# A change to a kernel

A Trainium2 kernel in raw Bass. Each change is traced through the code before it is run; then its result is given, and at the end why.

## The inputs

The reference program's inputs, by name, type and shape:

~~~text
x: float32 [1250, 512]
src: int32 [21250]
dst: int32 [21250]
L0_gnn_eps: float32 []
L0_gnn_W1: float32 [512, 1024]
L0_gnn_b1: float32 [1024]
L0_gnn_g1: float32 [1024]
L0_gnn_be1: float32 [1024]
L0_gnn_W2: float32 [1024, 512]
L0_gnn_b2: float32 [512]
L0_gnn_g2: float32 [512]
L0_gnn_be2: float32 [512]
L1_gnn_W1: float32 [512, 256]
L1_gnn_b1: float32 [256]
L1_gnn_W2: float32 [256, 512]
L1_gnn_b2: float32 [512]
~~~

## The kernel

This version passes the check below. Parts that the changes do not touch are left out, as marked.

~~~python
from contextlib import ExitStack
import concourse.bass as bass
from concourse import mybir
from concourse.alu_op_type import AluOpType as ALU
F32 = mybir.dt.float32
F32R = mybir.dt.float32r
BF16 = mybir.dt.bfloat16
I32 = mybir.dt.int32
ACT = mybir.ActivationFunctionType
AX_X = mybir.AxisListType.X
P = 128
EPS = 1e-5
BANK = 512
def cdiv(a, b):
    return -(-a // b)
def gnn_kernel(nc, x, src, dst, eps, w1, b1, g1, be1, w2, b2, g2, be2, lw1, lb1, lw2, lb2, out, a_spill):
    N, D = x.shape
    (E,) = src.shape
    H = w1.shape[1]
    L = lw1.shape[1]
    NT = cdiv(N, P)
    rows = [min(P, N - P * k) for k in range(NT)]
    DT, HT, LT = D // P, H // P, L // P
    WIN = 10
    NW = N // WIN
    RUN = 2 * P
    WG = 5
    NG = NW // WG
    KEYS = NT * WIN
    GCOLS = WG * KEYS
    ER = NW
    EC = E // ER
    assert N % WIN == 0 and NW % WG == 0 and E % ER == 0 and GCOLS <= BANK and NW <= P
    CH = [(0, 250), (250, 750), (750, 1250)]
    CHG = [5, 15, 25]
    assert CH[-1][1] == N and all(g * WG * WIN == c[1] for g, c in zip(CHG, CH))
    last_order = [1, 2, 0]
    BT = HT + DT
    BIG = 4096.0
    ctx = ExitStack()
    with ctx:
        def sem(name):
            return ctx.enter_context(nc.semaphore(name))
        base = cdiv(nc.sbuf_base, 64) * 64
        KB = 1024
# ... lines 46 to 48 left out
        R_W = R_W1S + DT * H * 4
        assert R_W >= R_H0 + 2 * DT * N * 4
        R_HOT = R_W + 32 * KB
        R_MISC = R_HOT + 2 * cdiv(N * 4, 64) * 64
        cursor = [R_MISC]
        def at(name, shape, dt, offset):
            return nc.alloc_sbuf_tensor_at(name, shape, dt, offset=offset)
        def misc(name, shape, dt):
            n = 4 if dt != BF16 else 2
            for s in shape[1:]:
                n *= s
            o = cursor[0]
            cursor[0] += cdiv(n, 32) * 32
            return at(name, shape, dt, o)
        xs = at("xs", [P, NT, D], F32, R_X)
        w1s = at("w1s", [P, DT, H], F32, R_W1S)
# ... lines 65 to 67 left out
        AT = at("AT", [P, NT, N], F32R, R_AT)
        h0h = [at(f"h0h{c}", [P, DT, c1 - c0], F32R, R_H0 + 2 * DT * c0 * 4) for c, (c0, c1) in enumerate(CH)]
        h0l = [at(f"h0l{c}", [P, DT, c1 - c0], F32R, R_H0 + DT * (c0 + c1) * 4) for c, (c0, c1) in enumerate(CH)]
        wh = at("wh", [P, HT, DT * P], F32R, R_W)
# ... lines 72 to 84 left out
        A = [at("A0", [P, 8, N], F32R, R_X2), at("A1", [P, NT - 8, N], F32R, R_AT)]
# ... lines 86 to 89 left out
        nodes = at("nodes", [P, N], F32, R_H0)
# ... lines 91 to 93 left out
        gen_0 = at("gen_0", [P, BANK], BF16, R_H0 + 10 * KB)
        TMP = [R_W]
        def tmp(name, shape, dt):
            o = TMP[0]
            TMP[0] += cdiv(shape[1] * 4, 32) * 32
            return at(name, shape, dt, o)
        dst_i = tmp("dst_i", [P, EC], I32)
        src_i = tmp("src_i", [P, EC], I32)
        dst_f = tmp("dst_f", [P, EC + 1], F32)
# ... lines 103 to 105 left out
        after = tmp("after", [P, NW], F32)
        below = tmp("below", [P, NW], F32)
        edge_row = tmp("edge_row", [P, NW], F32)
        less = tmp("less", [P, EC], F32)
        lo_n = tmp("lo_n", [P, 3], F32)
# ... lines 111 to 122 left out
        n_out = tmp("n_out", [P, 1], F32)
        par_r = tmp("par_r", [P, P], F32)
        ident = misc("ident", [P, P], F32)
# ... lines 126 to 128 left out
        win_col = misc("win_col", [P, 1], F32)
        ones = misc("ones", [P, 1], F32)
        one_r = misc("one_r", [1, P], F32R)
        flag = misc("flag", [1, 1], I32)
        eps_in = misc("eps_in", [P, 1], F32)
        eps1 = misc("eps1", [P, 1], F32)
        diag = misc("diag", [P, P], F32)
        epsc = misc("epsc", [P, 1], F32)
        par = misc("par", [P, 3 * BT], F32)
# ... lines 138 to 160 left out
        ps = ctx.enter_context(nc.psum_tensor("ps", [P, 8, BANK], F32))
        dst_in, prev_in, src_in, eps_in_s, par_in, lb1_in, b2_in = (
            sem(n) for n in ("dst_in", "prev_in", "src_in", "eps_in_s", "par_in", "lb1_in", "b2_in"))
        x_in, x_in2, w1_in, w2_in, lw_in, x_again = (sem(n) for n in ("x_in", "x_in2", "w1_in", "w2_in", "lw_in", "x_again"))
        stored = sem("stored")
        spilled = [sem(f"spilled{i}") for i in range(len(stage))]
        A_in = [sem(f"A_in{i}") for i in range(cdiv(NT, 2))]
        prev_set, const, ident_set = sem("prev_set"), sem("const"), sem("ident_set")
        dve = sem("dve")
        pool = sem("pool")
        rowsel, rowed, start_set, run_d_in, run_s_in = (
            sem(n) for n in ("rowsel", "rowed", "start_set", "run_d_in", "run_s_in"))
        keys_set, keys_T, counted, flag_set, par_T, par_set, diag_set = (
            sem(n) for n in ("keys_set", "keys_T", "counted", "flag_set", "par_T", "par_set", "diag_set"))
        xh_set, xl_set, w1h_set, w1l_set = (sem(n) for n in ("xh_set", "xl_set", "w1h_set", "w1l_set"))
        hot, built, AT_set = sem("hot"), sem("built"), sem("AT_set")
        gen_hot, gen_used, gen_sum, gen_copied = (
            sem(n) for n in ("gen_hot", "gen_used", "gen_sum", "gen_copied"))
        h0_sum, h0h_set, h0l_set = sem("h0_sum"), sem("h0h_set"), sem("h0l_set")
# ... lines 180 to 190 left out
        y_sum, ln2_mean, ln2_var, ln2_std, ln2_aff, out_even, out_odd = (
            sem(n) for n in ("y_sum", "ln2_mean", "ln2_var", "ln2_std", "ln2_aff", "out_even", "out_odd"))
        full = P * (N // P)
        def zbank(t, n):
            return 2 + 3 * (t % 2) + n
        def a1(part, kt):
            return part[kt // (HT // 2)][:, kt % (HT // 2), :]
        def a_rows(k):
            return A[0][:, k, :] if k < 8 else A[1][:, k - 8, :]
        AQ = cdiv(N, BANK)
        NJ = NT * AQ
        JT = 6
        assert NJ % JT == 0 and NJ // JT <= HT // 2 + 1 and NJ % len(stage) == 0
        VB = cdiv(LT * N, BANK)
# ... lines 205 to 215 left out
        def v_needed(k):
            return 1 + max(v_order.index(f // BANK) for m in range(LT)
                           for f in (m * N + P * k, m * N + P * k + rows[k] - 1))
        def part_cols(j):
            q = j % AQ
            return q * BANK, min(N, (q + 1) * BANK)
        def part_out(j):
            c0, c1 = part_cols(j)
            r = rows[j // AQ]
            return stage[j % len(stage)][0:r, 0:c1 - c0], ps[0:r, j % 2, 0:c1 - c0]
        NI = len(CH) * DT
# ... lines 227 to 237 left out
        def _(sp):
            sp.dma_start(dst_i[0:ER, :], dst.rearrange("(p f) -> p f", p=ER)).then_inc(dst_in, 16)
            sp.wait_ge(prev_set, 1)
            with nc.allow_non_contiguous_dma("one column of the edge rows"):
                sp.dma_start(prev_i[1:ER, :], dst.rearrange("(p f) -> p f", p=ER)[0:ER - 1, EC - 1:EC]
                             ).then_inc(prev_in, 16)
            sp.dma_start(src_i[0:ER, :], src.rearrange("(p f) -> p f", p=ER)).then_inc(src_in, 16)
            sp.dma_start(lb1r[:, :], lb1.rearrange("(o d) -> o d", o=1)).then_inc(lb1_in, 16)
            sp.wait_ge(run_d_in, 16)
            half = NT // 2
            sp.dma_start(xs[:, 0:half, :], x[0:half * P, :].rearrange("(t p) d -> p t d", p=P)).then_inc(x_in, 16)
            sp.dma_start(xs[:, half:NT - 1, :], x[half * P:full, :].rearrange("(t p) d -> p t d", p=P)
                         ).then_inc(x_in2, 16)
            sp.dma_start(xs[0:rows[-1], NT - 1, :], x[full:N, :]).then_inc(x_in2, 16)
            sp.dma_start(w1s[:, :, :], w1.rearrange("(k p) n -> p k n", p=P)).then_inc(w1_in, 16)
            sp.dma_start(b2_all[:, :], lb2.rearrange("(o d) -> o d", o=1).broadcast_to([P, D])).then_inc(b2_in, 16)
            sp.wait_ge(h0_sum, NI)
            sp.dma_start(w2s[:, :, :], w2.rearrange("(k p) n -> p k n", p=P)).then_inc(w2_in, 16)
            for j in range(NJ):
                sp.wait_ge((A_act, A_dve)[j % 2], j // 2 + 1)
                kd = j // AQ
                c0, c1 = part_cols(j)
                sp.dma_start(a_spill[P * kd:P * kd + rows[kd], c0:c1], part_out(j)[0]
                             ).then_inc(spilled[j % len(stage)], 16)
            sp.wait_ge(z_sum, HT)
            sp.dma_start(lws[:, :, :], lw1.rearrange("(k p) n -> p k n", p=P)).then_inc(lw_in, 16)
            sp.dma_start(lw2s[:, :, :], lw2.rearrange("(k p) n -> p k n", p=P)).then_inc(lw_in, 16)
            for i in range(len(stage)):
                sp.wait_ge(spilled[i], 16 * (NJ // len(stage)))
            sp.wait_ge(w2h_set, HT)
            sp.wait_ge(w2l_set, HT)
            sp.dma_start(xs[:, 0:NT - 1, :], x[0:full, :].rearrange("(t p) d -> p t d", p=P)).then_inc(x_again, 16)
            sp.dma_start(xs[0:rows[-1], NT - 1, :], x[full:N, :]).then_inc(x_again, 16)
            sp.wait_ge(a1_first_used, 1)
            for i, k in enumerate(range(0, NT, 2)):
                if k == 8:
                    sp.wait_ge(z_part, len(CH))
                if rows[k + 1] == P:
                    sp.dma_start(A[0][:, k:k + 2, :].bitcast(F32), a_spill[P * k:P * k + 2 * P, :].rearrange(
                        "(t p) n -> p t n", p=P)).then_inc(A_in[i], 16)
                else:
                    sp.dma_start(a_rows(k).bitcast(F32), a_spill[P * k:P * k + P, :]).then_inc(A_in[i], 16)
                    sp.dma_start(a_rows(k + 1)[0:rows[k + 1], :].bitcast(F32), a_spill[P * k + P:N, :]).then_inc(A_in[i], 16)
            for k in range(NT):
                sp.wait_ge((out_even, out_odd)[k % 2], k // 2 + 1)
                sp.dma_start(out[P * k:P * k + rows[k], :], xs[0:rows[k], k, :]).then_inc(stored, 16)
            sp.wait_ge(stored, 16 * NT)
            sp.wait_ge(src_in, 16)
        @block.gpsimd
        def _(pl):
            n = [0]
            def link(ins):
                n[0] += 1
                ins.then_inc(pool, 1)
                pl.wait_ge(pool, n[0])
            nc.gpsimd.memset(prev_i[:, :], -1).then_inc(prev_set, 1)
            nc.gpsimd.iota(win_row[:, :], pattern=[[WIN, NW]], base=0, channel_multiplier=0,
                           allow_small_or_imprecise_dtypes=True).then_inc(const, 1)
            nc.gpsimd.iota(win_col[:, :], pattern=[[0, 1]], base=0, channel_multiplier=WIN,
                           allow_small_or_imprecise_dtypes=True).then_inc(const, 1)
            nc.gpsimd.memset(dst_f[:, EC:EC + 1], float(EC)).then_inc(const, 1)
            nc.gpsimd.memset(ones[:, :], 1.0).then_inc(const, 1)
            nc.gpsimd.iota(iota2[:, :, :], pattern=[[1, P], [0, 2]], base=0, channel_multiplier=0,
                           allow_small_or_imprecise_dtypes=True).then_inc(const, 1)
            link(nc.gpsimd.memset(ident[:, :], 0.0))
            nc.gpsimd.affine_select(out=ident[:, :], in_=ident[:, :], compare_op=ALU.not_equal, fill=1.0,
                                    base=0, pattern=[[-1, P]], channel_multiplier=1).then_inc(ident_set, 1)
            nc.gpsimd.memset(epsc[:, :], EPS).then_inc(const, 1)
            nc.gpsimd.memset(one_r[:, :].bitcast(F32), 1.0).then_inc(const, 1)
            pl.wait_ge(start_set, 1)
            nc.gpsimd.indirect_dma_start(run_d[0:NW, :], None, dst.rearrange("(e o) -> e o", o=1),
                                         bass.IndirectOffsetOnAxis(ap=start_i[0:NW, :], axis=0)).then_inc(run_d_in, 16)
            nc.gpsimd.indirect_dma_start(run_s[0:NW, :], None, src.rearrange("(e o) -> e o", o=1),
                                         bass.IndirectOffsetOnAxis(ap=start_i[0:NW, :], axis=0)).then_inc(run_s_in, 16)
            nc.gpsimd.iota(nodes[:, :], pattern=[[1, N]], base=0, channel_multiplier=0,
                           allow_small_or_imprecise_dtypes=True).then_inc(const, 1)
            nc.gpsimd.memset(gen_0[:, :], 0.0).then_inc(const, 1)
            for k in range(NT):
                pl.wait_ge(xh_set, k + 1)
                nc.gpsimd.tensor_tensor(xl[0:rows[k], k, :], xs[0:rows[k], k, :],
                                        xh[0:rows[k], k, :].bitcast(F32), ALU.subtract).then_inc(xl_set, 1)
            pl.wait_ge(w1h_set, 1)
            for d in range(DT):
                nc.gpsimd.tensor_tensor(wl[:, :, d * P:d * P + P], w1s[:, d, :].rearrange("p (m c) -> p m c", c=P),
                                        wh[:, :, d * P:d * P + P].bitcast(F32), ALU.subtract).then_inc(w1l_set, 1)
            pl.wait_ge(h0_sum, NI)
            for k in range(NT):
                own = AT[0:rows[k], k, P * k:P * k + rows[k]]
                nc.gpsimd.tensor_tensor(own, own.bitcast(F32), ident[0:rows[k], 0:rows[k]], ALU.add
                                        ).then_inc(loops_set, 1)
            for t in range(HT):
                pl.wait_ge(w2h_set, t + 1)
                nc.gpsimd.tensor_tensor(wl[:, t, :], w2s[:, t, :], wh[:, t, :].bitcast(F32),
                                        ALU.subtract).then_inc(w2l_set, 1)
                if t < HT - 1:
                    pl.wait_ge(a1h_set, t + 1)
                    nc.gpsimd.tensor_tensor(a1(a1l, t), a32[t % 2][:, :], a1(a1h, t).bitcast(F32),
                                            ALU.subtract).then_inc(a1l_set, 1)
            pl.wait_ge(lwh_set, 3)
            nc.gpsimd.tensor_tensor(lw1l[:, :, :], lws[:, :, :], lw1h[:, :, :].bitcast(F32),
                                    ALU.subtract).then_inc(lwl_set, 1)
# ... lines 339 to 342 left out
            def u_low(k):
                pl.wait_ge(uh_set, k + 1)
                nc.gpsimd.tensor_tensor(ul[0:rows[k], k, :], u32[0:rows[k], k % 2, :],
                                        uh[0:rows[k], k, :].bitcast(F32), ALU.subtract).then_inc(ul_set, 1)
            for k in range(NT):
                u_low(k)
            for k in range(0, NT, 2):
                pl.wait_ge(ln2_aff, k + 1)
                r = rows[k]
                nc.gpsimd.tensor_scalar(xs[0:r, k, :], xs[0:r, k, :], ln_r[0:r, k, 0:1], ln_r[0:r, k, 1:2],
                                        ALU.mult, ALU.add).then_inc(out_even, 1)
        @block.scalar
        def _(act):
            for r, (v, t) in enumerate(((b1, HT), (g1, HT), (be1, HT), (b2, DT), (g2, DT), (be2, DT))):
                r0 = r * HT if r < 3 else 3 * HT + (r - 3) * DT
                act.dma_start(par_r[r0:r0 + t, :], v.rearrange("(t p) -> t p", p=P)).then_inc(par_in, 16)
            act.dma_start(eps_in[:, :], eps.rearrange("(o d) -> o d", o=1).broadcast_to([P, 1])).then_inc(eps_in_s, 16)
            for k in range(NT):
                if k == 0:
                    act.wait_ge(x_in, 16)
                if k == NT // 2:
                    act.wait_ge(x_in2, 32)
                nc.scalar.activation(xh[0:rows[k], k, :], xs[0:rows[k], k, :], ACT.Copy).then_inc(xh_set, 1)
            def group_out(g):
                act.wait_ge(built, g + 1)
                nc.scalar.activation(
                    AT[:, :, g * WG * WIN:(g + 1) * WG * WIN].rearrange("p k (w d) -> p k w d", w=WG),
                    ps[:, g % 2, 0:GCOLS].rearrange("p (w k d) -> p k w d", w=WG, k=NT), ACT.Copy
                ).then_inc(AT_set, 1)
            def h0_high(i):
                c, d = divmod(i, DT)
                c0, c1 = CH[c]
                act.wait_ge(h0_sum, i + 1)
                if i == NI - DT:
                    act.wait_ge(w1l_set, DT)
                nc.scalar.activation(h0h[c][:, d, :], ps[:, 2 + i % 6, 0:c1 - c0], ACT.Copy).then_inc(h0h_set, 1)
            act.wait_ge(flag_set, 1)
            bad = act.value_load(flag[0:1, 0:1], min_val=0, max_val=1)
            with act.If(bad == 0):
                for g in range(NG):
                    group_out(g)
                    if g == 8:
                        act.wait_ge(w1_in, 16)
                        nc.scalar.activation(wh[:, :, :].rearrange("p m (k c) -> p k m c", c=P),
                                             w1s[:, :, :].rearrange("p k (m c) -> p k m c", c=P),
                                             ACT.Copy).then_inc(w1h_set, 1)
                    for i in items_after[g]:
                        h0_high(i)
            with act.Else():
                act.wait_ge(AT_set, NG)
                act.wait_ge(w1_in, 16)
                nc.scalar.activation(wh[:, :, :].rearrange("p m (k c) -> p k m c", c=P),
                                     w1s[:, :, :].rearrange("p k (m c) -> p k m c", c=P),
                                     ACT.Copy).then_inc(w1h_set, 1)
                for i in range(NI - DT):
                    h0_high(i)
            for i in range(NI - DT, NI):
# ... lines 400 to 416 left out
            def w2_high(t):
                act.wait_ge(z_sum, t + 1)
                if t == 0:
                    act.wait_ge(w2_in, 16)
                nc.scalar.activation(wh[:, t, :], w2s[:, t, :], ACT.Copy).then_inc(w2h_set, 1)
            def A_out(j):
                act.wait_ge(A_T, j + 1)
                if j >= len(stage):
                    act.wait_ge(spilled[j % len(stage)], 16 * (j // len(stage)))
                o, i = part_out(j)
                nc.scalar.activation(o, i, ACT.Copy).then_inc(A_act, 1)
# ... lines 428 to 455 left out
            def ln_root(k):
                act.wait_ge(ln_var, k + 1)
                r = rows[k]
                nc.scalar.activation(ln_std[0:r, k:k + 1], ln_mv[0:r, k, 1:2], ACT.Sqrt,
                                     bias=epsc[0:r, :]).then_inc(ln_std_s, 1)
            def ln_apply(k):
                act.wait_ge(ln_aff, k + 1)
                r = rows[k]
                nc.scalar.activation(xs[0:r, k, :], xs[0:r, k, :], ACT.Identity, bias=ln_r[0:r, k, 1:2],
                                     scale=ln_r[0:r, k, 0:1]).then_inc(x1_set, 1)
            def xt_high(k):
                r = rows[k]
                act.wait_ge(x1_T, k + 1)
                if k == 0:
                    act.wait_ge(lwl_set, 3)
                if k >= 2:
                    act.wait_ge(u_sum, k - 1)
                nc.scalar.activation(xth[:, k % 2, :].rearrange("p (d c) -> p d c", c=P)[:, :, 0:r],
                                     ps[:, 1, :].rearrange("p (d c) -> p d c", c=P)[:, :, 0:r],
                                     ACT.Copy).then_inc(xth_set, 1)
            def u_relu(k):
                r = rows[k]
                act.wait_ge(u_sum, k + 1)
                if k >= 2:
                    act.wait_ge(ul_set, k - 1)
                nc.scalar.activation(u32[0:r, k % 2, :], ps[0:r, 2, 0:L], ACT.Relu).then_inc(u32_set, 1)
                act.wait_ge(u32_set, k + 1)
                nc.scalar.activation(uh[0:r, k, :], u32[0:r, k % 2, :], ACT.Copy).then_inc(uh_set, 1)
# ... lines 484 to 498 left out
            def ln2_root(k):
                act.wait_ge(ln2_mean, k + 1)
                if k == 0:
                    act.wait_ge(ul_set, NT)
                    act.wait_ge(u_sum, NT)
                r = rows[k]
                nc.scalar.activation(sq[k % 2][0:r, :], xs[0:r, k, :], ACT.Square, bias=ln_m[0:r, k, 1:2],
                                     accum_out=ln_q[0:r, k:k + 1]).then_inc(ln2_var, 1)
                act.wait_ge(ln2_var, k + 1)
                nc.scalar.activation(ln_std[0:r, k:k + 1], ln_q[0:r, k:k + 1], ACT.Sqrt,
                                     bias=epsc[0:r, :], scale=1.0 / D).then_inc(ln2_std, 1)
            def ln2_apply(k):
                act.wait_ge(ln2_aff, k + 1)
                r = rows[k]
                nc.scalar.activation(xs[0:r, k, :], xs[0:r, k, :], ACT.Identity, bias=ln_r[0:r, k, 1:2],
                                     scale=ln_r[0:r, k, 0:1]).then_inc(out_odd, 1)
# ... lines 515 to 520 left out
        def _(v):
            n = [0]
            def link(ins):
                n[0] += 1
                ins.then_inc(dve, 1)
                v.wait_ge(dve, n[0])
            v.wait_ge(dst_in, 16)
            v.wait_ge(const, 3)
            link(nc.vector.tensor_copy(dst_f[0:ER, 0:EC], dst_i[0:ER, :]))
            v.wait_ge(prev_in, 16)
# ... lines 531 to 533 left out
            nc.vector.tensor_tensor(edge_row[0:ER, :], after[0:ER, :], below[0:ER, :],
                                    ALU.subtract).then_inc(rowsel, 1)
            v.wait_ge(rowed, 1)
            link(nc.vector.tensor_scalar(less[0:NW, :], ps[0:NW, 2, 0:EC], win_col[0:NW, 0:1], 0.0, ALU.is_lt,
                                         ALU.add, accum_out=lo_n[0:NW, 0:1]))
            link(nc.vector.tensor_tensor(lo_n[0:NW, 1:2], lo_n[0:NW, 0:1], ps[0:NW, 2, EC:EC + 1], ALU.add))
            link(nc.vector.tensor_scalar(lo_n[0:NW, 2:3], lo_n[0:NW, 1:2], float(E - RUN), 0.0, ALU.min, ALU.max))
            nc.vector.tensor_copy(start_i[0:NW, :], lo_n[0:NW, 2:3]).then_inc(start_set, 1)
            v.wait_ge(eps_in_s, 16)
            v.wait_ge(ident_set, 1)
            link(nc.vector.tensor_scalar(eps1[:, :], eps_in[:, :], 1.0, None, ALU.add))
            nc.vector.tensor_scalar(diag[:, :], ident[:, :], eps1[:, 0:1], None, ALU.mult).then_inc(diag_set, 1)
            v.wait_ge(par_T, 1)
            nc.vector.tensor_copy(par[:, :], ps[:, 4, 0:3 * BT]).then_inc(par_set, 1)
            v.wait_ge(run_d_in, 16)
            link(nc.vector.tensor_scalar(off[0:NW, :], run_d[0:NW, :], win_col[0:NW, 0:1], None, ALU.subtract))
            nc.vector.tensor_scalar(over[0:NW, :], off[0:NW, :], float(WIN), BIG, ALU.is_ge, ALU.mult).then_inc(dve, 1)
            n[0] += 1
            link(nc.vector.tensor_scalar(under[0:NW, :], off[0:NW, :], 0.0, BIG, ALU.is_lt, ALU.mult))
# ... lines 553 to 555 left out
            v.wait_ge(run_s_in, 16)
            nc.vector.tensor_scalar(hi_i[0:NW, :], run_s[0:NW, :], 7, None, ALU.logical_shift_right).then_inc(dve, 1)
            nc.vector.tensor_scalar(lo_i[0:NW, :], run_s[0:NW, :], P - 1, None, ALU.bitwise_and).then_inc(dve, 1)
            n[0] += 2
            v.wait_ge(dve, n[0] - 1)
            nc.vector.scalar_tensor_tensor(out=key[0:NW, :], in0=hi_i[0:NW, :], scalar=float(WIN),
                                           in1=key0[0:NW, :], op0=ALU.mult, op1=ALU.add).then_inc(keys_set, 1)
            v.wait_ge(dve, n[0])
            nc.vector.tensor_copy(lo_f[0:NW, :], lo_i[0:NW, :]).then_inc(keys_set, 1)
            v.wait_ge(keys_T, 1)
            q = ps[:, 3, 0:4 * NW].rearrange("p (a c w) -> p a w c", a=2, c=2)
            link(nc.vector.tensor_copy(keyT[:, :, :], q[:, 0]))
            link(nc.vector.tensor_copy(loT[:, :, :], q[:, 1]))
            v.wait_ge(counted, 1)
            nc.vector.tensor_scalar(flag[0:1, :], ps[0:1, 5, 0:1], BIG * (NW * RUN - E), None,
                                    ALU.not_equal).then_inc(flag_set, 1)
            def one_hots(g):
                if g >= 2:
                    v.wait_ge(built, g - 1)
                w = slice(g * WG, (g + 1) * WG)
                nc.vector.tensor_tensor(
                    hot_s[g % 2][:, :, :, :], iota2[:, None, :, :].broadcast_to([P, WG, P, 2]),
                    loT[:, w, None, :].broadcast_to([P, WG, P, 2]), ALU.is_equal).then_inc(hot, 1)
                nc.vector.tensor_tensor(
                    hot_k[g % 2][:, :, :, :], iota2[:, None, 0:KEYS, :].broadcast_to([P, WG, KEYS, 2]),
                    keyT[:, w, None, :].broadcast_to([P, WG, KEYS, 2]), ALU.is_equal).then_inc(hot, 1)
            def h0_low(i):
                c, d = divmod(i, DT)
                c0, c1 = CH[c]
                v.wait_ge(h0h_set, i + 1)
                nc.vector.tensor_tensor(h0l[c][:, d, :], ps[:, 2 + i % 6, 0:c1 - c0],
                                        h0h[c][:, d, :].bitcast(F32), ALU.subtract).then_inc(h0l_set, 1)
            EARLY = 2
            for g in range(EARLY):
# ... lines 590 to 650 left out
            def A_out(j):
                v.wait_ge(A_T, j + 1)
                if j >= len(stage):
                    v.wait_ge(spilled[j % len(stage)], 16 * (j // len(stage)))
                o, i = part_out(j)
                nc.vector.tensor_copy(o, i).then_inc(A_dve, 1)
            v.wait_ge(loops_set, NT)
            def degree(k):
                nc.vector.tensor_reduce(deg1[:, k:k + 1], AT[:, k, :].bitcast(F32), AX_X, ALU.add).then_inc(deg_set, 1)
# ... lines 660 to 673 left out
            def ln_stats(k):
                r = rows[k]
                v.wait_ge(h2_T, k + 1)
                link(nc.vector.scalar_tensor_tensor(out=xs[0:r, k, :], in0=xs[0:r, k, :], scalar=2.0,
                                                    in1=ps[0:r, 0, :], op0=ALU.mult, op1=ALU.add))
                link(nc.vector.bn_stats(ln_s[0:r, k, :], xs[0:r, k, :]))
                nc.vector.bn_aggr(ln_mv[0:r, k, :], ln_s[0:r, k, :]).then_inc(ln_var, 1)
            def ln_scale(k, root, done):
                r = rows[k]
                v.wait_ge(root, k + 1)
                link(nc.vector.reciprocal(ln_r[0:r, k, 0:1], ln_std[0:r, k:k + 1]))
                nc.vector.scalar_tensor_tensor(out=ln_r[0:r, k, 1:2], in0=ln_mv[0:r, k, 0:1], scalar=-1.0,
                                               in1=ln_r[0:r, k, 0:1], op0=ALU.mult, op1=ALU.mult).then_inc(done, 1)
            def xt_low(k):
                r = rows[k]
                v.wait_ge(xth_set, k + 1)
                nc.vector.tensor_tensor(xtl[:, k % 2, :].rearrange("p (d c) -> p d c", c=P)[:, :, 0:r],
                                        ps[:, 1, :].rearrange("p (d c) -> p d c", c=P)[:, :, 0:r],
                                        xth[:, k % 2, :].rearrange("p (d c) -> p d c", c=P)[:, :, 0:r].bitcast(F32),
                                        ALU.subtract).then_inc(xtl_set, 1)
# ... lines 694 to 700 left out
            def base(k):
                r = rows[k]
                v.wait_ge(x1_T, k + 1)
                nc.vector.scalar_tensor_tensor(out=xs[0:r, k, :], in0=b2_all[0:r, :], scalar=deg1[0:r, k:k + 1],
                                               in1=xs[0:r, k, :], op0=ALU.mult, op1=ALU.add).then_inc(base_set, 1)
# ... lines 706 to 714 left out
            def ln2_sum(k):
                r = rows[k]
                v.wait_ge(y_sum, k + 1)
                link(nc.vector.tensor_tensor_reduce(out=xs[0:r, k, :], in0=ps[0:r, k % V0, :], in1=xs[0:r, k, :],
                                                    scale=1.0, scalar=0.0, op0=ALU.add, op1=ALU.add,
                                                    accum_out=ln_m[0:r, k, 0:1]))
                nc.vector.tensor_scalar(ln_m[0:r, k, 1:2], ln_m[0:r, k, 0:1], -1.0 / D, None,
                                        ALU.mult).then_inc(ln2_mean, 1)
            def ln2_scale(k):
                r = rows[k]
                v.wait_ge(ln2_std, k + 1)
                link(nc.vector.reciprocal(ln_r[0:r, k, 0:1], ln_std[0:r, k:k + 1]))
                nc.vector.tensor_tensor(ln_r[0:r, k, 1:2], ln_m[0:r, k, 1:2], ln_r[0:r, k, 0:1],
                                        ALU.mult).then_inc(ln2_aff, 1)
# ... lines 729 to 735 left out
        def _(pe):
            mm = nc.tensor.matmul
            pe.wait_ge(rowsel, 1)
            mm(ps[0:NW, 2, 0:EC], edge_row[0:ER, :], dst_f[0:ER, 0:EC], start=True, stop=True)
            mm(ps[0:NW, 2, EC:EC + 1], below[0:ER, :], dst_f[0:ER, EC:EC + 1], start=True, stop=True).then_inc(rowed, 1)
            pe.wait_ge(ident_set, 1)
            pe.wait_ge(par_in, 6 * 16)
            nc.tensor.transpose(ps[:, 4, 0:3 * BT], par_r[0:3 * BT, :], ident[0:3 * BT, 0:3 * BT]).then_inc(par_T, 1)
            pe.wait_ge(keys_set, 2)
            for a, s in enumerate((key, lo_f)):
                for c in range(2):
                    o = (2 * a + c) * NW
                    last = nc.tensor.transpose(ps[:, 3, o:o + NW], s[0:NW, c * P:c * P + P], ident[0:NW, 0:NW])
            last.then_inc(keys_T, 1)
            pe.wait_ge(const, 5)
            mm(ps[0:1, 5, 0:1], n_out[0:NW, :], ones[0:NW, :], start=True, stop=True).then_inc(counted, 1)
            def build(g):
                pe.wait_ge(hot, 2 * g + 2)
                if g >= 2:
                    pe.wait_ge(AT_set, g - 1)
                for w in range(WG):
                    for c in range(2):
                        last = mm(ps[:, g % 2, w * KEYS:(w + 1) * KEYS], hot_s[g % 2][:, w, :, c],
                                  hot_k[g % 2][:, w, :, c], start=(c == 0), stop=(c == 1))
                last.then_inc(built, 1)
            RING = 6
            def own(i):
                c, d = divmod(i, DT)
                c0, c1 = CH[c]
                if i >= RING:
                    pe.wait_ge(h0l_set, i - RING + 1)
                for k in range(c0 // P, cdiv(c1, P)):
                    a, b = max(c0, P * k), min(c1, P * k + P)
                    mm(ps[:, 2 + i % RING, a - c0:b - c0], xs[0:rows[k], k, d * P:d * P + P],
                       diag[0:rows[k], a - P * k:b - P * k], start=(a == c0), stop=False, skip_group_check=True)
            def aggregate(i, k):
                c, d = divmod(i, DT)
                c0, c1 = CH[c]
                r = rows[k]
                o = ps[:, 2 + i % 6, 0:c1 - c0]
                if k == 0:
                    if i >= RING:
                        own(i)
                    pe.wait_ge(AT_set, CHG[c])
                if i == 0:
                    pe.wait_ge(xl_set, k + 1)
                for j, part in enumerate((xh, xl)):
                    last = mm(o, part[0:r, k, d * P:d * P + P], AT[0:r, k, c0:c1], start=False,
                              stop=(k == NT - 1 and j == 1), skip_group_check=True)
                if k == NT - 1:
                    last.then_inc(h0_sum, 1)
            for g in range(2):
                build(g)
            pe.wait_ge(diag_set, 1)
            pe.wait_ge(par_set, 1)
            pe.wait_ge(flag_set, 1)
            pe.wait_ge(x_in, 16)
            pe.wait_ge(x_in2, 32)
            for i in range(RING):
                own(i)
            bad = pe.value_load(flag[0:1, 0:1], min_val=0, max_val=1)
            with pe.If(bad == 0):
                for g in range(NG):
# ... lines 799 to 802 left out
            with pe.Else():
                with pe.Fori(0, NT) as h:
# ... lines 805 to 809 left out
                    with pe.Fori(0, EC) as f:
                        pe.wait_ge(gen_hot, (h * EC + f) * 2 + 2)
                        for c, (c0, c1) in enumerate(CH):
                            last = mm(ps[:, 2 + c, 0:c1 - c0], gen_s[0:ER, :], gen_d[0:ER, c0:c1], start=False,
# ... lines 814 to 816 left out
                        last = mm(ps[:, 2 + c, 0:c1 - c0], gen_0[0:ER, 0:P], gen_0[0:ER, 0:c1 - c0], start=False,
                                  stop=True, skip_group_check=True)
                    last.then_inc(gen_sum, 1)
                for i in range(RING):
                    own(i)
                for u in units[0:(len(CH) - 1) * per]:
                    aggregate(*u)
            for u in tail_units:
                aggregate(*u)
            def A_rows(j):
                kd, q = divmod(j, AQ)
                pe.wait_ge(loops_set, kd + 1)
                if j >= 2:
                    pe.wait_ge((A_act, A_dve)[j % 2], j // 2)
                for ks in range(4 * q, min(NT, 4 * q + 4)):
                    o = (ks - 4 * q) * P
                    last = nc.tensor.transpose(ps[0:rows[kd], j % 2, o:o + rows[ks]],
                                               AT[0:rows[ks], ks, P * kd:P * kd + rows[kd]].bitcast(F32),
                                               ident[0:rows[ks], 0:rows[ks]])
                last.then_inc(A_T, 1)
            pe.wait_ge(w1l_set, DT)
            pair_at = [(1, DT - 1), (2, DT // 2 - 1), (2, DT - 1)]
            for t in range(HT):
                if t >= 2:
                    pe.wait_ge(act_set, 2 * t - 2)
                for c, (c0, c1) in enumerate(CH):
                    if t == 0:
                        pe.wait_ge(h0l_set, max(DT * (c + 1), 7 + c))
                    for d in range(DT):
                        for j, (w, h) in enumerate(((wh, h0h), (wl, h0h), (wh, h0l))):
# ... lines 847 to 851 left out
                            j0 = t * JT + 2 * pair_at.index((c, d))
                            for j in range(j0, min(NJ, j0 + 2)):
                                A_rows(j)
            half = HT // 2
            runs = [(t, 0, HT) for t in range(HT, BT - 2)]
            runs += [(t, k0, k0 + half) for k0 in (0, half) for t in (BT - 2, BT - 1)]
            def hidden2(t, k, j, c):
                w, a = ((wh, a1h), (wl, a1h), (wh, a1l))[j]
                c0, c1 = CH[c]
                return mm(ps[:, zbank(t, c), 0:c1 - c0], w[:, k, (t - HT) * P:(t - HT + 1) * P], a1(a, k)[:, c0:c1],
                          start=(k == 0 and j == 0), stop=(k == HT - 1 and j == 2))
# ... lines 863 to 886 left out
            def h2_rows(k):
                r = rows[k]
                if k < 2:
                    assert CH[0][1] >= P
                    pe.wait_ge(act_set, 2 * BT - 1 + k)
                if k >= 1:
                    pe.wait_ge(ln_var, k)
                for m in range(DT):
                    last = nc.tensor.transpose(ps[0:r, 0, m * P:m * P + P], h2[:, m, P * k:P * k + r], ident[:, :])
                last.then_inc(h2_T, 1)
            def x1_cols(k):
                r = rows[k]
                pe.wait_ge(x1_set, k + 1)
                if k >= 1:
                    pe.wait_ge(xtl_set, k)
                for d in range(DT):
                    last = nc.tensor.transpose(ps[:, 1, d * P:d * P + r], xs[0:r, k, d * P:d * P + P],
                                               ident[0:r, 0:r])
                last.then_inc(x1_T, 1)
# ... lines 906 to 924 left out
                def product(m, j, b, c0, c1):
                    f = m * N - b * BANK
                    return mm(ps[:, V0 + b, f + c0:f + c1], (uh, ul)[j][0:r, k, m * P:m * P + P], a_rows(k)[0:r, c0:c1],
                              start=(k == 0 and j == 0 and v_first[b] == m), stop=(k == NT - 1 and j == 1),
                              skip_group_check=True)
# ... lines 930 to 962 left out
_INS = ["x", "src", "dst", "L0_gnn_eps", "L0_gnn_W1", "L0_gnn_b1", "L0_gnn_g1", "L0_gnn_be1", "L0_gnn_W2",
        "L0_gnn_b2", "L0_gnn_g2", "L0_gnn_be2", "L1_gnn_W1", "L1_gnn_b1", "L1_gnn_W2", "L1_gnn_b2"]
def kernel(**inputs):
# ... lines 966 to 970 left out
    for name in _INS:
        a = np.ascontiguousarray(inputs[name]).reshape(np.shape(inputs[name]) or (1,))
        arrays[f"in_{name}"] = a
        args.append(nc.dram_tensor(f"in_{name}", a.shape, mybir.dt.from_np(a.dtype), kind="ExternalInput").ap())
    n, d = inputs["x"].shape
    args.append(nc.dram_tensor("out_0", (n, d), F32, kind="ExternalOutput").ap())
    args.append(nc.dram_tensor("a_spill", (n, n), F32, kind="Internal").ap())
# ... lines 978 to 981 left out
~~~

## The check

Each version is built for the chip and then run in the instruction-level simulator with its race detector on. The run must end, and the outputs must be finite and agree with the reference within bounds. A version can fail by a data race, a semaphore race, a deadlock, NaN or inf, wrong values, a read of memory that it has not written, or a refusal by the build. The simulator fills memory that was never written with NaN and refuses most reads of bytes that still belong to an earlier tile. The race detector takes semaphore waits and drains, with what follows from them, as order. Queue order serves between TensorE's matmuls and transposes, except in the row-tile case below; on another engine it does not order a compute instruction's write after an earlier compute instruction's read, whatever the distance. It also counts as data races, when nothing orders them, two engines on one PSUM bank and 32-partition quadrant, reads included; two matmuls from different row tiles of one tiling mode into one bank and quadrant; and two Pool instructions in which different Q7 cores both read or both write the same 16 partitions, the cores being counted from each operand's start partition. A wait on an engine's compute instruction covers its earlier compute instructions. Most reads of SBUF or PSUM bytes last written under another tensor's name are refused, padding included.

## Change 1, to the kernel above

~~~diff
--- before.py
+++ after.py
@@ -131,6 +131,7 @@
         one_r = misc("one_r", [1, P], F32R)
         flag = misc("flag", [1, 1], I32)
         eps_in = misc("eps_in", [P, 1], F32)
+        asked = misc("asked", [1, 1], F32)
         eps1 = misc("eps1", [P, 1], F32)
         diag = misc("diag", [P, P], F32)
         epsc = misc("epsc", [P, 1], F32)
@@ -165,6 +166,7 @@
         stored = sem("stored")
         spilled = [sem(f"spilled{i}") for i in range(len(stage))]
         A_in = [sem(f"A_in{i}") for i in range(cdiv(NT, 2))]
+        runs_asked = sem("runs_asked")
         prev_set, const, ident_set = sem("prev_set"), sem("const"), sem("ident_set")
         dve = sem("dve")
         pool = sem("pool")
@@ -191,6 +193,8 @@
         y_sum, ln2_mean, ln2_var, ln2_std, ln2_aff, out_even, out_odd = (
             sem(n) for n in ("y_sum", "ln2_mean", "ln2_var", "ln2_std", "ln2_aff", "out_even", "out_odd"))
         full = P * (N // P)
+        half = NT // 2
+        RING = 6
         def zbank(t, n):
             return 2 + 3 * (t % 2) + n
         def a1(part, kt):
@@ -241,11 +245,10 @@
             with nc.allow_non_contiguous_dma("one column of the edge rows"):
                 sp.dma_start(prev_i[1:ER, :], dst.rearrange("(p f) -> p f", p=ER)[0:ER - 1, EC - 1:EC]
                              ).then_inc(prev_in, 16)
+            sp.dma_start(xs[:, 0:half, :], x[0:half * P, :].rearrange("(t p) d -> p t d", p=P)).then_inc(x_in, 16)
             sp.dma_start(src_i[0:ER, :], src.rearrange("(p f) -> p f", p=ER)).then_inc(src_in, 16)
             sp.dma_start(lb1r[:, :], lb1.rearrange("(o d) -> o d", o=1)).then_inc(lb1_in, 16)
-            sp.wait_ge(run_d_in, 16)
-            half = NT // 2
-            sp.dma_start(xs[:, 0:half, :], x[0:half * P, :].rearrange("(t p) d -> p t d", p=P)).then_inc(x_in, 16)
+            sp.wait_ge(runs_asked, 1)
             sp.dma_start(xs[:, half:NT - 1, :], x[half * P:full, :].rearrange("(t p) d -> p t d", p=P)
                          ).then_inc(x_in2, 16)
             sp.dma_start(xs[0:rows[-1], NT - 1, :], x[full:N, :]).then_inc(x_in2, 16)
@@ -309,15 +312,16 @@
                                          bass.IndirectOffsetOnAxis(ap=start_i[0:NW, :], axis=0)).then_inc(run_d_in, 16)
             nc.gpsimd.indirect_dma_start(run_s[0:NW, :], None, src.rearrange("(e o) -> e o", o=1),
                                          bass.IndirectOffsetOnAxis(ap=start_i[0:NW, :], axis=0)).then_inc(run_s_in, 16)
-            nc.gpsimd.iota(nodes[:, :], pattern=[[1, N]], base=0, channel_multiplier=0,
-                           allow_small_or_imprecise_dtypes=True).then_inc(const, 1)
-            nc.gpsimd.memset(gen_0[:, :], 0.0).then_inc(const, 1)
+            nc.gpsimd.memset(asked[:, :], 0.0).then_inc(runs_asked, 1)
             for k in range(NT):
                 pl.wait_ge(xh_set, k + 1)
                 nc.gpsimd.tensor_tensor(xl[0:rows[k], k, :], xs[0:rows[k], k, :],
                                         xh[0:rows[k], k, :].bitcast(F32), ALU.subtract).then_inc(xl_set, 1)
-            pl.wait_ge(w1h_set, 1)
+            nc.gpsimd.iota(nodes[:, :], pattern=[[1, N]], base=0, channel_multiplier=0,
+                           allow_small_or_imprecise_dtypes=True).then_inc(const, 1)
+            nc.gpsimd.memset(gen_0[:, :], 0.0).then_inc(const, 1)
             for d in range(DT):
+                pl.wait_ge(w1h_set, d + 1)
                 nc.gpsimd.tensor_tensor(wl[:, :, d * P:d * P + P], w1s[:, d, :].rearrange("p (m c) -> p m c", c=P),
                                         wh[:, :, d * P:d * P + P].bitcast(F32), ALU.subtract).then_inc(w1l_set, 1)
             pl.wait_ge(h0_sum, NI)
@@ -357,10 +361,10 @@
                 r0 = r * HT if r < 3 else 3 * HT + (r - 3) * DT
                 act.dma_start(par_r[r0:r0 + t, :], v.rearrange("(t p) -> t p", p=P)).then_inc(par_in, 16)
             act.dma_start(eps_in[:, :], eps.rearrange("(o d) -> o d", o=1).broadcast_to([P, 1])).then_inc(eps_in_s, 16)
-            for k in range(NT):
+            def x_high(k):
                 if k == 0:
                     act.wait_ge(x_in, 16)
-                if k == NT // 2:
+                if k == half:
                     act.wait_ge(x_in2, 32)
                 nc.scalar.activation(xh[0:rows[k], k, :], xs[0:rows[k], k, :], ACT.Copy).then_inc(xh_set, 1)
             def group_out(g):
@@ -369,31 +373,39 @@
                     AT[:, :, g * WG * WIN:(g + 1) * WG * WIN].rearrange("p k (w d) -> p k w d", w=WG),
                     ps[:, g % 2, 0:GCOLS].rearrange("p (w k d) -> p k w d", w=WG, k=NT), ACT.Copy
                 ).then_inc(AT_set, 1)
+            def w1_high(d):
+                if d == 0:
+                    act.wait_ge(w1_in, 16)
+                nc.scalar.activation(wh[:, :, d * P:d * P + P], w1s[:, d, :].rearrange("p (m c) -> p m c", c=P),
+                                     ACT.Copy).then_inc(w1h_set, 1)
             def h0_high(i):
                 c, d = divmod(i, DT)
                 c0, c1 = CH[c]
                 act.wait_ge(h0_sum, i + 1)
+                if i == 0:
+                    act.wait_ge(const, 9)
                 if i == NI - DT:
                     act.wait_ge(w1l_set, DT)
                 nc.scalar.activation(h0h[c][:, d, :], ps[:, 2 + i % 6, 0:c1 - c0], ACT.Copy).then_inc(h0h_set, 1)
+            for k in range(half):
+                x_high(k)
             act.wait_ge(flag_set, 1)
             bad = act.value_load(flag[0:1, 0:1], min_val=0, max_val=1)
             with act.If(bad == 0):
                 for g in range(NG):
                     group_out(g)
-                    if g == 8:
-                        act.wait_ge(w1_in, 16)
-                        nc.scalar.activation(wh[:, :, :].rearrange("p m (k c) -> p k m c", c=P),
-                                             w1s[:, :, :].rearrange("p k (m c) -> p k m c", c=P),
-                                             ACT.Copy).then_inc(w1h_set, 1)
+                    if half + g < NT:
+                        x_high(half + g)
+                    if g >= 8 and g % 2 == 0 and (g - 8) // 2 < DT:
+                        w1_high((g - 8) // 2)
                     for i in items_after[g]:
                         h0_high(i)
             with act.Else():
+                for k in range(half, NT):
+                    x_high(k)
                 act.wait_ge(AT_set, NG)
-                act.wait_ge(w1_in, 16)
-                nc.scalar.activation(wh[:, :, :].rearrange("p m (k c) -> p k m c", c=P),
-                                     w1s[:, :, :].rearrange("p k (m c) -> p k m c", c=P),
-                                     ACT.Copy).then_inc(w1h_set, 1)
+                for d in range(DT):
+                    w1_high(d)
                 for i in range(NI - DT):
                     h0_high(i)
             for i in range(NI - DT, NI):
@@ -534,9 +546,9 @@
             nc.vector.tensor_tensor(edge_row[0:ER, :], after[0:ER, :], below[0:ER, :],
                                     ALU.subtract).then_inc(rowsel, 1)
             v.wait_ge(rowed, 1)
-            link(nc.vector.tensor_scalar(less[0:NW, :], ps[0:NW, 2, 0:EC], win_col[0:NW, 0:1], 0.0, ALU.is_lt,
+            link(nc.vector.tensor_scalar(less[0:NW, :], ps[0:NW, 0, 0:EC], win_col[0:NW, 0:1], 0.0, ALU.is_lt,
                                          ALU.add, accum_out=lo_n[0:NW, 0:1]))
-            link(nc.vector.tensor_tensor(lo_n[0:NW, 1:2], lo_n[0:NW, 0:1], ps[0:NW, 2, EC:EC + 1], ALU.add))
+            link(nc.vector.tensor_tensor(lo_n[0:NW, 1:2], lo_n[0:NW, 0:1], ps[0:NW, 0, EC:EC + 1], ALU.add))
             link(nc.vector.tensor_scalar(lo_n[0:NW, 2:3], lo_n[0:NW, 1:2], float(E - RUN), 0.0, ALU.min, ALU.max))
             nc.vector.tensor_copy(start_i[0:NW, :], lo_n[0:NW, 2:3]).then_inc(start_set, 1)
             v.wait_ge(eps_in_s, 16)
@@ -544,7 +556,7 @@
             link(nc.vector.tensor_scalar(eps1[:, :], eps_in[:, :], 1.0, None, ALU.add))
             nc.vector.tensor_scalar(diag[:, :], ident[:, :], eps1[:, 0:1], None, ALU.mult).then_inc(diag_set, 1)
             v.wait_ge(par_T, 1)
-            nc.vector.tensor_copy(par[:, :], ps[:, 4, 0:3 * BT]).then_inc(par_set, 1)
+            nc.vector.tensor_copy(par[:, :], ps[:, 1, 0:3 * BT]).then_inc(par_set, 1)
             v.wait_ge(run_d_in, 16)
             link(nc.vector.tensor_scalar(off[0:NW, :], run_d[0:NW, :], win_col[0:NW, 0:1], None, ALU.subtract))
             nc.vector.tensor_scalar(over[0:NW, :], off[0:NW, :], float(WIN), BIG, ALU.is_ge, ALU.mult).then_inc(dve, 1)
@@ -563,11 +575,11 @@
             v.wait_ge(dve, n[0])
             nc.vector.tensor_copy(lo_f[0:NW, :], lo_i[0:NW, :]).then_inc(keys_set, 1)
             v.wait_ge(keys_T, 1)
-            q = ps[:, 3, 0:4 * NW].rearrange("p (a c w) -> p a w c", a=2, c=2)
+            q = ps[:, 0, 0:4 * NW].rearrange("p (a c w) -> p a w c", a=2, c=2)
             link(nc.vector.tensor_copy(keyT[:, :, :], q[:, 0]))
             link(nc.vector.tensor_copy(loT[:, :, :], q[:, 1]))
             v.wait_ge(counted, 1)
-            nc.vector.tensor_scalar(flag[0:1, :], ps[0:1, 5, 0:1], BIG * (NW * RUN - E), None,
+            nc.vector.tensor_scalar(flag[0:1, :], ps[0:1, 1, 0:1], BIG * (NW * RUN - E), None,
                                     ALU.not_equal).then_inc(flag_set, 1)
             def one_hots(g):
                 if g >= 2:
@@ -736,19 +748,33 @@
         def _(pe):
             mm = nc.tensor.matmul
             pe.wait_ge(rowsel, 1)
-            mm(ps[0:NW, 2, 0:EC], edge_row[0:ER, :], dst_f[0:ER, 0:EC], start=True, stop=True)
-            mm(ps[0:NW, 2, EC:EC + 1], below[0:ER, :], dst_f[0:ER, EC:EC + 1], start=True, stop=True).then_inc(rowed, 1)
+            mm(ps[0:NW, 0, 0:EC], edge_row[0:ER, :], dst_f[0:ER, 0:EC], start=True, stop=True)
+            mm(ps[0:NW, 0, EC:EC + 1], below[0:ER, :], dst_f[0:ER, EC:EC + 1], start=True, stop=True).then_inc(rowed, 1)
             pe.wait_ge(ident_set, 1)
             pe.wait_ge(par_in, 6 * 16)
-            nc.tensor.transpose(ps[:, 4, 0:3 * BT], par_r[0:3 * BT, :], ident[0:3 * BT, 0:3 * BT]).then_inc(par_T, 1)
+            nc.tensor.transpose(ps[:, 1, 0:3 * BT], par_r[0:3 * BT, :], ident[0:3 * BT, 0:3 * BT]).then_inc(par_T, 1)
+            def own(i, k0=0, k1=NT):
+                c, d = divmod(i, DT)
+                c0, c1 = CH[c]
+                if i >= RING:
+                    pe.wait_ge(h0l_set, i - RING + 1)
+                for k in range(max(k0, c0 // P), min(k1, cdiv(c1, P))):
+                    a, b = max(c0, P * k), min(c1, P * k + P)
+                    mm(ps[:, 2 + i % RING, a - c0:b - c0], xs[0:rows[k], k, d * P:d * P + P],
+                       diag[0:rows[k], a - P * k:b - P * k], start=(a == c0), stop=False, skip_group_check=True)
+            pe.wait_ge(diag_set, 1)
+            pe.wait_ge(x_in, 16)
+            for i in range(RING):
+                own(i, 0, half)
+            pe.wait_ge(par_set, 1)
             pe.wait_ge(keys_set, 2)
             for a, s in enumerate((key, lo_f)):
                 for c in range(2):
                     o = (2 * a + c) * NW
-                    last = nc.tensor.transpose(ps[:, 3, o:o + NW], s[0:NW, c * P:c * P + P], ident[0:NW, 0:NW])
+                    last = nc.tensor.transpose(ps[:, 0, o:o + NW], s[0:NW, c * P:c * P + P], ident[0:NW, 0:NW])
             last.then_inc(keys_T, 1)
             pe.wait_ge(const, 5)
-            mm(ps[0:1, 5, 0:1], n_out[0:NW, :], ones[0:NW, :], start=True, stop=True).then_inc(counted, 1)
+            mm(ps[0:1, 1, 0:1], n_out[0:NW, :], ones[0:NW, :], start=True, stop=True).then_inc(counted, 1)
             def build(g):
                 pe.wait_ge(hot, 2 * g + 2)
                 if g >= 2:
@@ -758,27 +784,19 @@
                         last = mm(ps[:, g % 2, w * KEYS:(w + 1) * KEYS], hot_s[g % 2][:, w, :, c],
                                   hot_k[g % 2][:, w, :, c], start=(c == 0), stop=(c == 1))
                 last.then_inc(built, 1)
-            RING = 6
-            def own(i):
-                c, d = divmod(i, DT)
-                c0, c1 = CH[c]
-                if i >= RING:
-                    pe.wait_ge(h0l_set, i - RING + 1)
-                for k in range(c0 // P, cdiv(c1, P)):
-                    a, b = max(c0, P * k), min(c1, P * k + P)
-                    mm(ps[:, 2 + i % RING, a - c0:b - c0], xs[0:rows[k], k, d * P:d * P + P],
-                       diag[0:rows[k], a - P * k:b - P * k], start=(a == c0), stop=False, skip_group_check=True)
             def aggregate(i, k):
                 c, d = divmod(i, DT)
                 c0, c1 = CH[c]
-                r = rows[k]
-                o = ps[:, 2 + i % 6, 0:c1 - c0]
+                o = ps[:, 2 + i % RING, 0:c1 - c0]
                 if k == 0:
                     if i >= RING:
                         own(i)
                     pe.wait_ge(AT_set, CHG[c])
+                    if i < RING:
+                        own(i, half)
                 if i == 0:
                     pe.wait_ge(xl_set, k + 1)
+                r = rows[k]
                 for j, part in enumerate((xh, xl)):
                     last = mm(o, part[0:r, k, d * P:d * P + P], AT[0:r, k, c0:c1], start=False,
                               stop=(k == NT - 1 and j == 1), skip_group_check=True)
@@ -786,13 +804,7 @@
                     last.then_inc(h0_sum, 1)
             for g in range(2):
                 build(g)
-            pe.wait_ge(diag_set, 1)
-            pe.wait_ge(par_set, 1)
             pe.wait_ge(flag_set, 1)
-            pe.wait_ge(x_in, 16)
-            pe.wait_ge(x_in2, 32)
-            for i in range(RING):
-                own(i)
             bad = pe.value_load(flag[0:1, 0:1], min_val=0, max_val=1)
             with pe.If(bad == 0):
                 for g in range(NG):
@@ -817,8 +829,9 @@
                         last = mm(ps[:, 2 + c, 0:c1 - c0], gen_0[0:ER, 0:P], gen_0[0:ER, 0:c1 - c0], start=False,
                                   stop=True, skip_group_check=True)
                     last.then_inc(gen_sum, 1)
+                pe.wait_ge(AT_set, NG)
                 for i in range(RING):
-                    own(i)
+                    own(i, 0, half)
                 for u in units[0:(len(CH) - 1) * per]:
                     aggregate(*u)
             for u in tail_units:
@@ -852,9 +865,9 @@
                             j0 = t * JT + 2 * pair_at.index((c, d))
                             for j in range(j0, min(NJ, j0 + 2)):
                                 A_rows(j)
-            half = HT // 2
+            mid = HT // 2
             runs = [(t, 0, HT) for t in range(HT, BT - 2)]
-            runs += [(t, k0, k0 + half) for k0 in (0, half) for t in (BT - 2, BT - 1)]
+            runs += [(t, k0, k0 + mid) for k0 in (0, mid) for t in (BT - 2, BT - 1)]
             def hidden2(t, k, j, c):
                 w, a = ((wh, a1h), (wl, a1h), (wh, a1l))[j]
                 c0, c1 = CH[c]
~~~

### Trace

1. Hunks in order.
- `asked` [1,1] F32 and semaphore `runs_asked` are added. `half = NT // 2` and `RING = 6` move to the outer scope.
- SP: the first `xs` load goes ahead of `src_i`; `wait_ge(run_d_in, 16)` becomes `wait_ge(runs_asked, 1)`.
- Pool: memset of `asked`; `nodes` and `gen_0` move behind the `xl` loop; the `w1h_set` wait goes per `d`.
- ACT: `x_high`, `w1_high`, a `const` 9 wait in `h0_high(0)`, interleaving with `group_out`.
- DVE and PE setup results move from banks 2, 4, 3, 5 to banks 0, 1, 0, 1.
- PE: `own` gets `k0, k1`, half runs early, the rest in `aggregate`; the waits on `x_in2` and others move or vanish; `Else` gains `AT_set` NG; `half` becomes `mid`.

2. Sizes. N=1250 from `CH`, so NT=10, half=5, `rows[9]`=98, NW=125, NG=25, GCOLS=500. `ps[0:r, 0, :]` used whole against D columns gives D=512, DT=4, NI=12. HT is at least 8 by the `NJ // JT` assert (5 <= HT//2+1). The added `asked` costs 32 bytes per partition; the total cannot be formed and the growth is small.

3. Bank 0 in setup. PE writes `ps[0:NW, 0, 0:EC]` and column EC; DVE waits `rowed` 1 and reads both under `link`. The next writer of bank 0 is the key transposes, behind `keys_set` 2, which DVE raises after those reads. DVE reads `q` after `keys_T` 1, both copies linked. Then `build(0)` writes bank 0 behind `hot` 2, raised after them on DVE. The accesses alternate with a wait between each pair.

4. Bank 1 in setup. The transpose of `par_r` raises `par_T`; DVE copies `par` and raises `par_set`; PE waits `par_set` 1 before the `n_out` matmul. DVE reads `ps[0:1, 1, 0:1]` after `counted`. Does `build(1)` overwrite that early? It waits `hot` 4, and every `one_hots` call stands after the `flag` instruction on DVE, so a wait on it covers that read. While DVE reads `q` in bank 0, PE may write `n_out` in bank 1: different banks, no collision.

5. Early `own(i, 0, 5)`, i=0..5. Items 0..3 have c=0, columns 0..250, k=0,1. Items 4, 5 have c=1, k=1..4, nodes 250..640. All `xs` rows come from blocks 0..4, covered by `x_in` 16; `diag` by `diag_set` 1. Banks 2..7 have no other writer now. No DVE or ACT instruction printed reads them at this stage.

6. Deferred `own(i, 5)`. For i=0..3 the range is max(5,0) to min(10,2): empty. For i=4, 5 it is k=5, a=640, columns 390..500 of banks 6, 7, `start=False`. Is that a correct overwrite? The `start=True` at a=250 cleared the whole bank's bits, and the Trainium skill's PSUM page says a matmul without that flag overwrites where the bit is clear. No other start hits banks 6 or 7 in between, and `aggregate` for the same item adds only afterwards. The values agree with the undivided sum.

7. Who guarantees `xs[5]` for that matmul, now that PE no longer waits `x_in2`? In the fast path it stands behind `AT_set` 15. ACT raises `AT_set` in `group_out`; `x_high(5)`, with `wait_ge(x_in2, 32)`, runs after `group_out(0)`. `AT_set` 15 therefore comes after the `x_in2` wait on ACT. For i=6, `own(6)` runs after i=0..5 of the ring by its `h0l_set` 1 wait, likewise later. In `Else`, `AT_set` need not come from ACT, but item 0 makes PE wait `xl_set` up to 10, hence `xh_set` 10 and `x_in2`. The order of `units` is unseen; item 0 leading is what `h0_sum` counting requires.

8. ACT against deadlock. `x_high(0..4)` need only `x_in`, issued by SP after `prev_set`. Then `group_out(g)` and `x_high(5+g)` for g=0..4 give `xh_set` 10 after `AT_set` 5. PE's `aggregate(0, 0)` waits `AT_set` 5 and `xl_set` 1; `aggregate(0, 9)` waits `xl_set` 10, which Pool gives once `x_high(9)` is done. That instruction waits on nothing PE does after group 4. `w1_high(0..3)` run at g=8, 10, 12, 14; g=16 gives 4 and stops. Pool then yields `w1l_set` 4 before ACT needs it at i=8. In `Else`, blocks 5..9 are cast before the `AT_set` NG wait, so Pool reaches `nodes` and `gen_0`. No cycle appears.

9. `nodes` moved later, at R_H0, 5000 bytes; `h0h[0]` is R_H0..+4000, `h0l[0]` +4000..+8000, `h0h[1]` +8000..+16000 over `gen_0` at +10 KB. Is there a race with `h0h`? The `const` increments: win_row 1, win_col 2, dst_f 3, ones 4, iota2 5, epsc 6, one_r 7, nodes 8, gen_0 9. `act.wait_ge(const, 9)` in `h0_high(0)` covers both. DVE's `h0l` waits `h0h_set`, after that wait. Pool reaches 9 with `xh_set` 10, before `h0_sum` 1 can come anyway. All increments of `const` are Pool's, in one queue.

10. `w1_high`. `wh[:, :, d*P:d*P+P]` against `w1s[:, d, :]` split as m, c: both [128, HT, 128], the same element map as the removed rearrange. Pool reads slice d behind `w1h_set` d+1; PE waits `w1l_set` DT. `wh` starts at R_W, over the temporaries: `w1_high(0)` follows `group_out(8)`, hence `built` 9 and `hot` 18, after DVE's and PE's setup reads. The `src_i` load lies under `wh` too; its printed wait is SP's last line. It still goes out on SP ahead of `w1s`, and the removed `run_d_in` wait never concerned `src_in`.

11. SP's lost `run_d_in` wait. `runs_asked` is raised by a Pool memset after `start_set`, so the later loads still follow the window search; only the gather's completion is no longer awaited. DVE waits `run_d_in` and `run_s_in` itself before reading. The early load of `xs` meets no printed earlier user.

12. `half` in PE: without the rename the local would capture `own`'s value; `mid` removes that. Other uses could stand in the unprinted part of hidden; nothing printed shows one. In `Else` PE now waits `AT_set` NG before redoing `own(i, 0, half)`, and `aggregate` adds block 5. Its waits for `gen_0` are partly unprinted.

13. Weighing. No printed line leaves a race, cycle or wrong index. The riskiest new access is the block 5 `own` matmul without an `x_in2` wait, closed by `AT_set` 15 following ACT's `x_in2` wait; next is `nodes` over `h0h`, closed by `const` 9. The forecast is a pass, with residual doubt in the unprinted generic branch and uses of `half`.

Verdict before the run: it passes the check (chance of passing: 80 in 100).

### Result

The version passed the check.

## Why change 1 passed

A near version failed with a data race:

~~~text
RaceCondition: Single-core race (core 0)
WRITE(h0h0_55) without proper synchronization with prior op WRITE(nodes_86) which is Pool instruction #29, but this WRITE is only synchronized with Pool instructions through #28.
Prior Instruction I-314 :  PL Iota out=[dt.float32@nodes_86_set:[[1250, 128], [1, 1250]]] pattern=[[1, 1250]] base=0 channel_multiplier=0  update:S[const]++1
Current Instruction I-449 : ACT Activation wait:S[h0_sum]>=1 out=[dt.float32r@h0h0_55_set:[[1000, 128], [1, 250]]] in=[dt.float32@ps_set+1024:[[4096, 128], [1, 250]], 0, 1, 0] func=ActivationFunctionType.Copy  update:S[h0h_set]++1
~~~

From that version to this one:

~~~diff
--- before.py
+++ after.py
@@ -383,4 +383,6 @@
                 c0, c1 = CH[c]
                 act.wait_ge(h0_sum, i + 1)
+                if i == 0:
+                    act.wait_ge(const, 9)
                 if i == NI - DT:
                     act.wait_ge(w1l_set, DT)
~~~

Moving `nodes` and `gen_0` behind the `xl` loop is the most delicate edit. `nodes` takes 5000 bytes from R_H0, where `h0h[0]` (4000 bytes) also starts.

In the kernel before the change, the iota stood ahead of the `xl` loop. PE's `pe.wait_ge(xl_set, k + 1)`, up to 10 for item 0, therefore covered it as an earlier Pool instruction, and `h0_sum` carried that order to ACT.

After the move, `xl_set` 10 covers Pool only up to the last subtract. In `h0_high(0)`, `act.wait_ge(const, 9)` restores the order: the nine `const` increments end with `nodes` (8) and `gen_0` (9), so ACT writes `h0h[0]` after both. The DVE writes of `h0l` follow through `h0h_set`.

The near version lacks just that wait. Its message names I-314, the iota into `nodes`, Pool instruction #29, and I-449, the ACT copy into `h0h0_55`, whose printed wait is `S[h0_sum]>=1` and which is ordered only through #28. #28 is likely the tenth `xl` subtract, which directly precedes the iota in the code.

The deciding rule comes from the check and the message: a wait on an engine's compute instruction covers its earlier compute instructions, not later ones.

On a chip. No chip run of this version is shown, and a pass in the simulator leaves that open.

The trace in hindsight. The forecast was right. Step 9 decided it, through `const` 9.

Step 9 is false in "before h0_sum 1 can come anyway": `h0_sum` 1 needs `xl_set` 10, which precedes `nodes` on Pool, so the sum can come first, as the near run reports.

Step 7 is false in "runs after i=0..5 of the ring by its h0l_set 1 wait": `h0l_set` 1 shows only that item 0 is done, which still implies `xl_set` 10 and so `x_in2`.

Step 12 is false in "the local would capture `own`'s value": an assignment `half = HT // 2` in the PE function would leave `half` unassigned at the early `own(i, 0, half)`.

Step 7 left the order of `units` to left-out lines, step 12 the generic branch, and step 10 left the order of `src_i` against `wh` open. The pass settles these for the paths the check ran; which branch it took is not shown.

To carry over. When a compute instruction's write to shared bytes is moved later on its engine's queue, find which semaphore wait used to cover it, and check that the next user of those bytes on another engine waits, itself or through other engines, on the increment of a compute instruction at or after its new place, or that an explicit drain behind it, with what follows from it, gives the order.
